# A change to a kernel

A Trainium2 kernel in Tile for eight cores. Each change is traced through the code before it is run; then its result is given, and at the end why.

## The inputs

From the reference program:

~~~python
kernel_name = 'mk_adj_preln_d1_adj_768_d8fa71'
_drawn_inputs = setup_float32
def setup_float32(seed: int = 0):
    np.random.seed(seed)
    _w = jnp.asarray
    def _rec_inputs():
        import jax
        import jax.numpy as jnp
        _gk = jax.random.key(0)
        x = -0.0004039 + 1 * jax.random.normal(jax.random.fold_in(_gk, 1), (128, 64, 768), jnp.float32)
        _w = (1.0 + jnp.arange(64, dtype=jnp.float32)) ** -0.5
        _w = _w / _w.mean()
        _pij = jnp.clip(0.125 * _w[:, None] * _w[None, :], 0.0, 1.0)
        _a = jax.random.uniform(jax.random.fold_in(_gk, 2), (128, 64, 64)) < _pij
        _af = _a.astype(jnp.float32)
        adj = _af
        return x, adj
    x, adj = _rec_inputs()
    def _L0_gnn_setup():
        import jax, jax.numpy as jnp
        import numpy as np
        B, S, H, L = (32, 512, 768, 2)
        def _layer_norm(z, a, b, eps=0.001):
            mu = jnp.mean(z, axis=-1, keepdims=True)
            sigma = jnp.std(z, axis=-1, keepdims=True, ddof=1)
            return (z - mu) / (sigma + eps) * a + b
        key = jax.random.key(0)
        ks = jax.random.split(key, 6)
        hidden_state = jax.random.normal(ks[0], (B, S, H), dtype=jnp.float32)
        adjacency_matrix = (jax.random.uniform(ks[1], (B, S, S)) < 0.2).astype(jnp.float32)
        W_left = 0.05 * jax.random.normal(ks[2], (L, H, H), dtype=jnp.float32)
        W_right = 0.05 * jax.random.normal(ks[3], (L, H, H), dtype=jnp.float32)
        W_lin = 0.05 * jax.random.normal(ks[4], (L, H, H), dtype=jnp.float32)
        b_lin = jnp.zeros((L, H), dtype=jnp.float32)
        ln_a = jnp.ones((L, H), dtype=jnp.float32)
        ln_b = jnp.zeros((L, H), dtype=jnp.float32)
        return {'hidden_state': hidden_state, 'adjacency_matrix': adjacency_matrix, 'W_left': W_left, 'W_right': W_right, 'W_lin': W_lin, 'b_lin': b_lin, 'ln_a': ln_a, 'ln_b': ln_b}
    _L0_gnn_all = _L0_gnn_setup()
    _L0_gnn_in = {k: v for k, v in _L0_gnn_all.items() if k in ('W_left', 'W_right', 'W_lin', 'b_lin', 'ln_a', 'ln_b', )}
    del _L0_gnn_all
    return {
        "x": x,
        "adj": adj,
        "L0_gnn_W_left": _L0_gnn_in["W_left"],
        "L0_gnn_W_right": _L0_gnn_in["W_right"],
        "L0_gnn_W_lin": _L0_gnn_in["W_lin"],
        "L0_gnn_b_lin": _L0_gnn_in["b_lin"],
        "L0_gnn_ln_a": _L0_gnn_in["ln_a"],
        "L0_gnn_ln_b": _L0_gnn_in["ln_b"],
    }
def setup_float32(seed=0):
    import zlib
    import numpy as np
    out = dict(_drawn_inputs(seed))
    spreads = {'L0_gnn_b_lin': (0.0, 0.1), 'L0_gnn_ln_a': (1.0, 0.2), 'L0_gnn_ln_b': (0.0, 0.1)}
    factors = {}
    for name, (base, spread) in spreads.items():
        noise = np.random.default_rng([zlib.crc32(name.encode()), seed]).standard_normal(out[name].shape)
        drawn = base * np.exp(spread * noise) if base else spread * noise
        out[name] = jnp.asarray(drawn.astype(out[name].dtype))
    for name, factor in factors.items():
        out[name] = (out[name] * factor).astype(out[name].dtype)
    return out
def setup_inputs():
    return {k: jnp.asarray(v).astype(jnp.bfloat16) for k, v in setup_float32(0).items()}
~~~

## The kernel

This version passes the check below.

~~~python
import math
from contextlib import ExitStack
import concourse.tile as tile
from concourse import bass, mybir
from concourse.libnrt import PhysicalAddress, logical_to_physical_core_id
from concourse.masks import make_identity
from concourse.kernels.custom_comms.operand import get_peer_info
FP32 = mybir.dt.float32
BF16 = mybir.dt.bfloat16
ACT = mybir.ActivationFunctionType
ALU = mybir.AluOpType
ENG = mybir.EngineType
P = 128
H = 768
HH = H // 2
C = H // P
S = 64
NT = 8
NARMS = 512
def input_shard_spec():
    return {
        "x": (("core_a", "core_b", "hbm"), None, None),
        "adj": (("core_a", "core_b", "hbm"), None, None),
    }
def _core(arm, rank):
    base = arm.logical - arm.logical % 8
    phys = logical_to_physical_core_id(base + rank, arm.node_id_4, trn_type="TRN2")
    return PhysicalAddress.from_phys(phys, node_id=arm.node_id_4)
def kernel(tc, ins, outs):
    nc = tc.nc
    W_l, W_r, W_n = ins["L0_gnn_W_left"], ins["L0_gnn_W_right"], ins["L0_gnn_W_lin"]
    b_lin, ln_a, ln_b = ins["L0_gnn_b_lin"], ins["L0_gnn_ln_a"], ins["L0_gnn_ln_b"]
    xf = ins["x"].rearrange("g s h -> (g s) h")
    adj = ins["adj"]
    outf = outs[0].rearrange("g s h -> (g s) h")
    inv_t = 1.0 / math.sqrt(H)
    with ExitStack() as es, ExitStack() as l0:
        def pool(name, bufs, stack=es, **k):
            return stack.enter_context(tc.tile_pool(name=name, bufs=bufs, **k))
        const = pool("const", 1)
        wpool = pool("w", 1)
        acts = pool("acts", 1)
        npool = pool("n", 2)
        work = pool("work", 2)
        opool = pool("o", 3)
        tailp = pool("tail", 1)
        small = pool("small", 8)
        spool = pool("sc", 2)
        ps_big = pool("psbig", 3, space=bass.MemoryType.PSUM)
        ps_sc = pool("pssc", 2, space=bass.MemoryType.PSUM)
        w0 = pool("w0", 1, l0)
        z0 = pool("z0", 3, l0)
        zz = pool("zz", 4, l0)
        xt = [acts.tile([P, H], BF16, name=f"x{t}") for t in range(NT)]
        hlt_ = [acts.tile([P, H + 2], BF16, name=f"hl{i}") for i in range(4)]
        bx = [acts.tile([P, H], BF16, name=f"bx{t}") for t in range(NT)]
        h0 = [w0.tile([P, C, P], BF16, name=f"h0_{t}") for t in range(NT)]
        h1 = [acts.tile([P, C, P], BF16, name=f"h1_{t}") for t in range(NT)]
        wl = [w0.tile([P, C, H], BF16, name="wl0"), wpool.tile([P, C, H], BF16, name="wl1")]
        wr = [w0.tile([P, C, H], BF16, name="wr0"), wpool.tile([P, C, H], BF16, name="wr1")]
        wT = [w0.tile([P, C, H], BF16, name="wT0"), wpool.tile([P, C, H], BF16, name="wT1")]
        def tr_tile():
            return ps_big.tile([P, 16, P], BF16, name="big")
        def load_x(t):
            nc.sync.dma_start(out=xt[t][:], in_=xf[t * P : (t + 1) * P, :])
        def load_w(w, src, l, cs=range(C)):
            for c in cs:
                nc.sync.dma_start(out=w[:, c, :], in_=src[l, c * P : (c + 1) * P, :])
        ident = const.tile([P, P], BF16, name="ident")
        make_identity(nc, ident[:])
        ones = const.tile([1, P], BF16, name="ones")
        nc.vector.memset(ones[:], 1.0)
        wsrc = const.tile([P, 512], BF16, name="wsrc")
        nc.vector.memset(wsrc[:], 0.0)
        mhalf = const.tile([P, 1], FP32, name="mhalf")
        phalf = const.tile([P, 1], FP32, name="phalf")
        nc.vector.memset(mhalf[:], -0.5)
        nc.vector.memset(phalf[:], 0.5)
        a1 = const.tile([P, H], BF16, name="a1")
        b1 = const.tile([P, H], BF16, name="b1")
        adj_n = const.tile([P, NT, S], BF16, name="adj_n")
        adj_c = const.tile([P, NT // 2, 2, S], BF16, name="adj_c")
        blin = [const.tile([P, H], BF16, name=f"blin{l}") for l in range(2)]
        ab = [w0.tile([P, H], BF16, name=f"ab{i}") for i in range(2)]
        load_x(0)
        for k in range(2):
            nc.sync.dma_start_transpose(
                out=wT[0][:, :, k * HH : (k + 1) * HH], in_=W_n[0, k * HH : (k + 1) * HH, :]
            )
            if k == 0:
                load_x(1)
        load_w(wl[0], W_l, 0, range(4))
        nc.sync.dma_start(out=blin[0][:], in_=b_lin[0, :].partition_broadcast(P))
        load_x(2)
        load_w(wl[0], W_l, 0, range(4, C))
        load_x(3)
        load_w(wr[0], W_r, 0)
        nc.sync.dma_start(out=adj_n[:], in_=adj.rearrange("(t g) i j -> (g i) t j", g=2))
        for u in range(2):
            for g in range(2):
                nc.sync.dma_start(
                    out=adj_c[u * S : (u + 1) * S, :, g, :],
                    in_=adj.rearrange("(v u g) i j -> u g i v j", u=2, g=2)[u, g],
                )
        nc.sync.dma_start(out=ab[0][:], in_=ln_a[0, :].partition_broadcast(P))
        nc.sync.dma_start(out=ab[1][:], in_=ln_b[0, :].partition_broadcast(P))
        for t in range(4, NT):
            load_x(t)
        nc.sync.dma_start(out=a1[:], in_=ln_a[1, :].partition_broadcast(P))
        nc.sync.dma_start(out=b1[:], in_=ln_b[1, :].partition_broadcast(P))
        nc.sync.dma_start(out=blin[1][:], in_=b_lin[1, :].partition_broadcast(P))
        pT = [const.tile([P, P], BF16, name=f"pT{i}") for i in range(4)]
        for p in pT:
            nc.gpsimd.memset(p[:], 0.0)
        for q in hlt_:
            nc.gpsimd.memset(q[:, H : H + 1], 1.0)
        mLR = const.tile([P, NT, 2, S], BF16, name="mLR")
        adjT = const.tile([P, NT, S], BF16, name="adjT")
        def prep_masks():
            tp = ps_sc.tile([P, 4, P], BF16, name="sc")
            for v in range(NT // 2):
                nc.tensor.transpose(tp[:, v, :], adj_c[:, v].rearrange("p g j -> p (g j)"), ident[:])
            nc.vector.tensor_copy(adjT[:], tp[:, :4].rearrange("p v (u i) -> p (v u) i", u=2))
            for g in range(2):
                rows = slice(g * S, (g + 1) * S)
                nc.gpsimd.affine_select(
                    out=mLR[rows, :, 0, :], in_=adjT[rows], pattern=[[0, NT], [-1, S]], compare_op=ALU.is_ge,
                    fill=0.0, base=0, channel_multiplier=1,
                )
                nc.gpsimd.affine_select(
                    out=mLR[rows, :, 1, :], in_=adj_n[rows], pattern=[[0, NT], [1, S]], compare_op=ALU.is_gt,
                    fill=0.0, base=0, channel_multiplier=-1,
                )
        def stats(src):
            st = small.tile([P, 2, 6], FP32, name="st")
            mv = small.tile([P, 2], FP32, name="mv")
            for k in range(2):
                nc.vector.bn_stats(st[:, k, :], src[:, k * HH : (k + 1) * HH])
            nc.vector.bn_aggr(mv[:], st[:])
            return mv
        xs = {}
        def x_stats(t):
            mv = stats(xt[t][:])
            ve = small.tile([P, 1], FP32, name="ve")
            nc.vector.tensor_scalar(ve[:], mv[:, 1:2], 1e-5, None, op0=ALU.add)
            rs = small.tile([P, 1], FP32, name="rs")
            nc.gpsimd.tensor_tensor(rs[:], ve[:], mhalf[:], op=ALU.pow)
            xs[t] = (mv, rs)
        def x_z(t):
            mv, rs = xs[t]
            z = z0.tile([P, H], BF16, name="zx")
            nc.vector.tensor_scalar(z[:], xt[t][:], mv[:, 0:1], rs[:], op0=ALU.subtract, op1=ALU.mult)
            xs[t] = z
        def x_tr(t):
            tp = tr_tile()
            for c in range(C):
                nc.tensor.transpose(tp[:, c, :], xs[t][:, c * P : (c + 1) * P], ident[:])
            nc.scalar.activation(h0[t][:], tp[:, :C], ACT.Relu)
        def x_bias(t):
            mv, rs = xs[t]
            nm = small.tile([P, 1], FP32, name="nmx")
            nc.vector.tensor_scalar(nm[:], mv[:, 0:1], rs[:], -1.0, op0=ALU.mult, op1=ALU.mult)
            xs[t] = (nm, rs)
        def x_dma(t):
            nm, rs = xs[t]
            zr = z0.tile([P, H], BF16, name="zr")
            nc.scalar.activation(zr[:], xt[t][:], ACT.Relu, bias=nm[:], scale=rs[:])
            nc.sync.dma_start_transpose(out=h0[t][:], in_=zr[:])
        def halves(ap):
            return ap.rearrange("p (k f) -> p k f", k=2)
        def proj(w, h, dst, ks=(0, 1), ps=None):
            if ps is None:
                ps = ps_big.tile([P, 2, 512], FP32, name="big")
            for hc in range(ks[0] * 3, ks[-1] * 3 + 3):
                o = ps[:, hc // 3, (hc % 3) * P : (hc % 3 + 1) * P]
                for oc in range(C):
                    nc.tensor.matmul(
                        o, lhsT=w[:, oc, hc * P : (hc + 1) * P], rhs=h[:, oc, :],
                        start=(oc == 0), stop=(oc == C - 1),
                    )
            if 1 in ks:
                nc.scalar.copy(halves(dst.rearrange("p c n -> p (c n)")), ps[:, :, :HH])
            return ps
        lps = {}
        def LIh(l, t, k):
            last = l == 1 and t == NT - 1
            if k == 0 or last:
                lps[l, t] = ps_big.tile([P, 2, 512], FP32, name="big")
            ps = lps[l, t]
            h = hsrc[l][t]
            for kc in range(C):
                nc.tensor.matmul(
                    ps[:, k, :HH], lhsT=h[:, kc, :], rhs=wT[l][:, kc, k * HH : (k + 1) * HH],
                    start=(kc == 0), stop=(kc == C - 1 and not last),
                )
            if last:
                nc.tensor.matmul(
                    ps[:, k, :HH], lhsT=ones[:], rhs=blin[l][0:1, k * HH : (k + 1) * HH], start=False, stop=True
                )
            if last:
                q = hlt_[t % 4]
                ks = slice(k * HH, (k + 1) * HH)
                nc.scalar.copy(q[:, ks], ps[:, k, :HH])
                hls[l, t] = q
            elif k == 1:
                q = hlt_[t % 4]
                nc.vector.tensor_tensor(halves(q[:, :H]), ps[:, :, :HH], halves(blin[l][:]), op=ALU.add)
                hls[l, t] = q
        def scores(hs, nns, t0, fill=None):
            n = len(hs)
            ps = ps_sc.tile([P, 2, P], FP32, name="sc")
            for i in range(n):
                for kc in range(C):
                    for g in range(2):
                        r = slice(g * S, (g + 1) * S)
                        nc.tensor.matmul(
                            ps[r, i, :], lhsT=hs[i][:, kc, r], rhs=nns[i][:, :, kc, r],
                            start=(kc == 0), stop=(kc == C - 1),
                        )
            pv = ps[:, :n, :].rearrange("p i (d s) -> p i d s", d=2)
            tb = spool.tile([P, 2, 2, S], FP32, name="tb")
            ta = spool.tile([P, 2, S], FP32, name="ta")
            te = spool.tile([P, 2, S], FP32, name="te")
            ts = slice(t0, t0 + n)
            nc.vector.tensor_tensor(tb[:, :n], pv, mLR[:, ts], op=ALU.mult)
            nc.vector.tensor_tensor(ta[:, :n], tb[:, :n, 0, :], tb[:, :n, 1, :], op=ALU.add)
            nc.scalar.activation(te[:, :n], ta[:, :n], ACT.Exp, scale=inv_t)
            if fill is not None:
                fill()
            for i in range(n):
                for g in range(2):
                    r = slice(g * S, (g + 1) * S)
                    nc.vector.tensor_tensor(pT[(t0 + i) % 4][r, r], te[r, i, :], adjT[r, t0 + i, :], op=ALU.mult)
        def attend(t, hlt):
            ps = ps_big.tile([P, 2, 512], FP32, name="big")
            p = pT[t % 4]
            nc.tensor.matmul(ps[:, 1, : HH + 1], lhsT=p[:], rhs=hlt[:, HH : H + 1], start=True, stop=True)
            nc.tensor.matmul(ps[:, 0, :HH], lhsT=p[:], rhs=hlt[:, :HH], start=True, stop=True)
            r = small.tile([P, 1], FP32, name="r")
            nc.vector.tensor_scalar(r[:], ps[:, 1, HH : HH + 1], 1e-10, None, op0=ALU.add)
            nc.vector.reciprocal(r[:], r[:])
            c = work.tile([P, H], BF16, name="c")
            nc.scalar.activation(halves(c[:]), ps[:, :, :HH], ACT.Identity, scale=r[:])
            return c
        def c_stats(c):
            mv = stats(c[:])
            sd = small.tile([P, 1], FP32, name="sd")
            nc.gpsimd.tensor_tensor(sd[:], mv[:, 1:2], phalf[:], op=ALU.pow)
            return mv, sd
        def inv_den(sd):
            ri = small.tile([P, 1], FP32, name="ri")
            nc.vector.tensor_scalar(ri[:], sd[:], math.sqrt(H / (H - 1.0)), 1e-3, op0=ALU.mult, op1=ALU.add)
            nc.vector.reciprocal(ri[:], ri[:])
            return ri
        zq = {}
        hls = {}
        nn = {}
        hsrc = [h0, h1]
        def LI(l, t):
            LIh(l, t, 0)
            LIh(l, t, 1)
        def NL(l, t):
            nn[l, t] = npool.tile([P, 2, C, P], BF16, name=f"nn{t % 2}")
            proj(wl[l], hsrc[l][t], nn[l, t][:, 0])
        def NLa(l, t):
            nn[l, t] = npool.tile([P, 2, C, P], BF16, name=f"nn{t % 2}")
            return proj(wl[l], hsrc[l][t], nn[l, t][:, 0], (0,))
        def NLb(l, t, ps):
            proj(wl[l], hsrc[l][t], nn[l, t][:, 0], (1,), ps)
        def NR(l, t):
            proj(wr[l], hsrc[l][t], nn[l, t][:, 1])
        def NRh(l, t, k, ps=None):
            return proj(wr[l], hsrc[l][t], nn[l, t][:, 1], (k,), ps)
        def SC(l, *g, fill=None):
            scores([hsrc[l][t] for t in g], [nn[l, t] for t in g], g[0], fill)
        def CT0(*g):
            cs = [attend(t, hls[0, t]) for t in g]
            st = [c_stats(c) for c in cs]
            t1s = []
            for t, c, (mv, sd) in zip(g, cs, st):
                t1 = z0.tile([P, H], BF16, name="t0")
                nc.vector.scalar_tensor_tensor(
                    t1[:], c[:], mv[:, 0:1], ab[0][:], op0=ALU.subtract, op1=ALU.mult
                )
                t1s.append(t1)
            for t, t1, (mv, sd) in zip(g, t1s, st):
                ri = inv_den(sd)
                z = zz.tile([P, H], BF16, name="z")
                nc.vector.scalar_tensor_tensor(z[:], t1[:], ri[:], ab[1][:], op0=ALU.mult, op1=ALU.add)
                zq[t] = z
        def h_tr(t):
            zr = z0.tile([P, H], BF16, name="zr")
            nc.scalar.activation(zr[:], zq[t][:], ACT.Relu)
            nc.sync.dma_start_transpose(out=h1[t][:], in_=zr[:])
        def add_bx(t):
            nc.gpsimd.tensor_tensor(bx[t][:], xt[t][:], b1[:], op=ALU.add)
        def warm(n):
            ps = ps_sc.tile([P, 512], FP32, name="sc")
            for i in range(n):
                nc.tensor.matmul(ps[:], lhsT=ident[:], rhs=wsrc[:], start=True, stop=True)
        with tc.manual_schedule(engines={ENG.PE, ENG.DVE, ENG.Activation, ENG.Pool}):
            x_stats(0)
            x_z(0)
            warm(9)
            x_tr(0)
            warm(2)
            x_stats(1)
            LIh(0, 0, 0)
            x_z(1)
            x_tr(1)
            LIh(0, 0, 1)
            nc.sync.dma_start_transpose(out=wT[1][:], in_=W_n[1, :, :])
            load_w(wl[1], W_l, 1)
            load_w(wr[1], W_r, 1)
            x_stats(2)
            LI(0, 1)
            x_z(2)
            x_stats(3)
            NL(0, 0)
            x_z(3)
            x_tr(2)
            NL(0, 1)
            LI(0, 2)
            prep_masks()
            x_tr(3)
            NR(0, 0)
            x_stats(4)
            x_bias(4)
            x_stats(5)
            x_bias(5)
            NR(0, 1)
            x_dma(4)
            x_dma(5)
            LI(0, 3)
            SC(0, 0, 1)
            for a, b, e, f in ((0, 1, 2, 3), (2, 3, 4, 5), (4, 5, 6, 7)):
                NL(0, e)
                if a == 2:
                    LIh(0, e, 1)
                elif a == 4:
                    LI(0, e)
                CT0(a, b)
                if a == 2:
                    x_stats(7)
                    x_bias(7)
                NL(0, f)
                if a == 2:
                    x_dma(6)
                NR(0, e)
                NR(0, f)
                if a == 2:
                    x_dma(7)
                if a > 0:
                    h_tr(a - 2)
                    LI(0, f)
                else:
                    LIh(0, 4, 0)
                SC(0, e, f)
                if a == 0:
                    x_stats(6)
                    x_bias(6)
                else:
                    h_tr(b - 2)
                for t in (a, b):
                    add_bx(t)
            NL(1, 0)
            LI(1, 0)
            CT0(6, 7)
            add_bx(6)
            add_bx(7)
            NL(1, 1)
            h_tr(4)
            NR(1, 0)
            h_tr(5)
            NR(1, 1)
            h_tr(6)
            LI(1, 1)
            h_tr(7)
            l0.close()
            recv = pool("recv", 1).tile([P, NT, 7, H], BF16, name="recv")
            with tc.collective(replica_groups=[list(range(8))], shared_outs=[recv[:]], sems=NT + 4) as cc:
                def exchange(t, parts, sems, nrow):
                    rows = [slice(g * P // nrow, (g + 1) * P // nrow) for g in range(nrow)]
                    pieces = [(o, cs, rs) for o, cs in parts for rs in rows]
                    for arm in tc.SwitchCoreId([ENG.Pool, ENG.SP], n=NARMS):
                        rank = arm.logical % 8
                        if rank == 0:
                            if t == 0:
                                cc.wait_entry_barrier(synchronizes=[])
                            total = sum(
                                get_peer_info(_core(arm, r), arm.pa).peer_dma_mask.bit_count() for r in range(1, 8)
                            )
                            for o, cs in parts:
                                nc.sync.dma_start(out=outf[t * P : (t + 1) * P, cs], in_=o[:])
                            for sem, (o, cs, rs) in zip(sems, pieces):
                                cc.wait_inc(cc.sems[sem], total, acquire=[recv[rs, t, :, cs]])
                                nc.sync.dma_start(
                                    out=outf[NT * P :, cs].rearrange("(r t p) h -> t p r h", r=7, p=P)[t, rs],
                                    in_=recv[rs, t, :, cs],
                                )
                        else:
                            dst = _core(arm, 0)
                            for sem, (o, cs, rs) in zip(sems, pieces):
                                cc.remote_dma(
                                    recv[rs, t, rank - 1, cs], o[rs, :], remote_sem=cc.sems[sem],
                                    pid=dst.pnc, routing_id=dst.rid,
                                    dma_engine_mask=get_peer_info(arm.pa, dst).peer_dma_mask,
                                )
                def send(t, o):
                    if t < 6:
                        exchange(t, [(o, slice(0, H))], [t], 1)
                    else:
                        exchange(t, [(o, slice(0, H))], [6, 7], 2)
                def emit(t, o, v):
                    nc.vector.tensor_tensor(o[:], v[:], xt[t][:], op=ALU.max)
                    send(t, o)
                def CTa(*g):
                    cs = [attend(t, hls[1, t]) for t in g]
                    return [(t, c, *c_stats(c)) for t, c in zip(g, cs)]
                def scale1(t, c, mv, sd):
                    t1 = work.tile([P, H], BF16, name="t1")
                    nc.vector.scalar_tensor_tensor(
                        t1[:], c[:], mv[:, 0:1], a1[:], op0=ALU.subtract, op1=ALU.mult
                    )
                    return t1
                def finish1v(t, t1, sd, ri=None):
                    if ri is None:
                        ri = inv_den(sd)
                    v = work.tile([P, H], BF16, name="v")
                    nc.vector.scalar_tensor_tensor(v[:], t1[:], ri[:], bx[t][:], op0=ALU.mult, op1=ALU.add)
                    return v
                def finish1(t, t1, sd):
                    emit(t, opool.tile([P, H], BF16, name="o"), finish1v(t, t1, sd))
                def put(t, v):
                    emit(t, opool.tile([P, H], BF16, name="o"), v)
                def CTv(t):
                    ((_, c, mv, sd),) = CTa(t)
                    return finish1v(t, scale1(t, c, mv, sd), sd)
                def CT1(*g):
                    for t, c, mv, sd in CTa(*g):
                        finish1(t, scale1(t, c, mv, sd), sd)
                def CTlast(t, mid):
                    ps = [ps_big.tile([P, 2, 512], FP32, name="big") for k in range(2)]
                    p = pT[t % 4]
                    q = hls[1, t]
                    nc.tensor.matmul(ps[0][:, 1, 0:1], lhsT=p[:], rhs=q[:, H : H + 1], start=True, stop=True)
                    nc.tensor.matmul(ps[0][:, 0, :HH], lhsT=p[:], rhs=q[:, :HH], start=True, stop=True)
                    nc.tensor.matmul(ps[1][:, 0, :HH], lhsT=p[:], rhs=q[:, HH:H], start=True, stop=True)
                    r = small.tile([P, 1], FP32, name="r")
                    nc.vector.tensor_scalar(r[:], ps[0][:, 1, 0:1], 1e-10, None, op0=ALU.add)
                    nc.vector.reciprocal(r[:], r[:])
                    mid()
                    c = [tailp.tile([P, HH], BF16, name=f"c_{k}") for k in range(2)]
                    st = small.tile([P, 2, 6], FP32, name="st")
                    mv = small.tile([P, 2], FP32, name="mv")
                    nc.scalar.activation(c[0][:], ps[0][:, 0, :HH], ACT.Identity, scale=r[:])
                    nc.scalar.activation(c[1][:], ps[1][:, 0, :HH], ACT.Identity, scale=r[:])
                    for k in range(2):
                        nc.vector.bn_stats(st[:, k, :], c[k][:])
                    nc.vector.bn_aggr(mv[:], st[:])
                    sd = small.tile([P, 1], FP32, name="sd")
                    nc.gpsimd.tensor_tensor(sd[:], mv[:, 1:2], phalf[:], op=ALU.pow)
                    t1 = [tailp.tile([P, HH], BF16, name=f"t1_{k}") for k in range(2)]
                    cols = [slice(k * HH, (k + 1) * HH) for k in range(2)]
                    for k in range(2):
                        nc.vector.scalar_tensor_tensor(
                            t1[k][:], c[k][:], mv[:, 0:1], a1[:, cols[k]], op0=ALU.subtract, op1=ALU.mult
                        )
                    ri = inv_den(sd)
                    v = [tailp.tile([P, HH], BF16, name=f"v_{k}") for k in range(2)]
                    o = [tailp.tile([P, HH], BF16, name=f"o_{k}") for k in range(2)]
                    nc.scalar.activation(t1[1][:], t1[1][:], ACT.Identity, scale=ri[:])
                    nc.vector.scalar_tensor_tensor(
                        v[0][:], t1[0][:], ri[:], bx[t][:, cols[0]], op0=ALU.mult, op1=ALU.add
                    )
                    nc.vector.tensor_tensor(o[0][:], v[0][:], xt[t][:, cols[0]], op=ALU.max)
                    nc.vector.tensor_tensor(v[1][:], t1[1][:], bx[t][:, cols[1]], op=ALU.add)
                    nc.vector.tensor_tensor(o[1][:], v[1][:], xt[t][:, cols[1]], op=ALU.max)
                    exchange(t, list(zip(o, cols)), range(8, 12), 2)
                SC(1, 0, 1)
                NL(1, 2)
                LI(1, 2)
                CT1(0, 1)
                NL(1, 3)
                NR(1, 2)
                NR(1, 3)
                LI(1, 3)
                SC(1, 2, 3)
                NL(1, 4)
                LI(1, 4)
                p2, p3 = CTa(2, 3)
                t2 = scale1(*p2)
                ri = {}
                def rinv(t, sd):
                    def f():
                        ri[t] = inv_den(sd)
                    return f
                NR(1, 4)
                LIh(1, 5, 0)
                SC(1, 4, fill=rinv(2, p2[3]))
                v2 = finish1v(2, t2, None, ri[2])
                LIh(1, 5, 1)
                put(2, v2)
                NL(1, 5)
                c4 = attend(4, hls[1, 4])
                put(3, finish1v(3, scale1(*p3), p3[3]))
                mv4, sd4 = c_stats(c4)
                t4 = scale1(4, c4, mv4, sd4)
                NR(1, 5)
                LIh(1, 6, 0)
                SC(1, 5, fill=rinv(4, sd4))
                LIh(1, 6, 1)
                v4 = finish1v(4, t4, None, ri[4])
                NL(1, 6)
                c5 = attend(5, hls[1, 5])
                put(4, v4)
                mv5, sd5 = c_stats(c5)
                p5 = (5, c5, mv5, sd5)
                t5 = scale1(*p5)
                NR(1, 6)
                pl = NLa(1, 7)
                r5 = []
                SC(1, 6, fill=lambda: r5.append(inv_den(p5[3])))
                NLb(1, 7, pl)
                v5 = finish1v(5, t5, None, r5[0])
                c6 = attend(6, hls[1, 6])
                put(5, v5)
                mv6, sd6 = c_stats(c6)
                t6 = scale1(6, c6, mv6, sd6)
                NR(1, 7)
                LIh(1, 7, 0)
                v6 = [tailp.tile([P, HH], BF16, name=f"w{k}") for k in range(2)]
                o6 = [tailp.tile([P, HH], BF16, name=f"q{k}") for k in range(2)]
                cols6 = [slice(k * HH, (k + 1) * HH) for k in range(2)]
                r6 = []
                def half6(k):
                    if k == 0:
                        r6.append(inv_den(sd6))
                    nc.vector.scalar_tensor_tensor(
                        v6[k][:], t6[:, cols6[k]], r6[0][:], bx[6][:, cols6[k]], op0=ALU.mult, op1=ALU.add
                    )
                    if k == 1:
                        nc.vector.tensor_tensor(o6[1][:], v6[1][:], xt[6][:, cols6[1]], op=ALU.max)
                SC(1, 7, fill=lambda: half6(0))
                nc.vector.tensor_tensor(o6[0][:], v6[0][:], xt[6][:, cols6[0]], op=ALU.max)
                LIh(1, 7, 1)
                half6(1)
                exchange(6, list(zip(o6, cols6)), [6, 7], 1)
                CTlast(7, lambda: None)
~~~

## The check

Each version is built for the chip and then run in the instruction-level simulator with its race detector on. The run must end, and the outputs must be finite and agree with the reference within bounds. A version can fail by a data race, a semaphore race, a deadlock, NaN or inf, wrong values, a read of memory that it has not written, or a refusal by the build. The simulator fills memory that was never written with NaN and refuses most reads of bytes that still belong to an earlier tile. Tile gives a tile its slot at its first write; tiles of one tag take their slots in the order in which the code first writes them, while other ready work may be reordered; a deadlock over slots is found when the kernel is built. The race detector takes semaphore waits and drains, with what follows from them, as order. Queue order serves between TensorE's matmuls and transposes, except in the row-tile case below; on another engine it does not order a compute instruction's write after an earlier compute instruction's read, whatever the distance. It also counts as data races, when nothing orders them, two engines on one PSUM bank and 32-partition quadrant, reads included; two matmuls from different row tiles of one tiling mode into one bank and quadrant; and two Pool instructions in which different Q7 cores both read or both write the same 16 partitions, the cores being counted from each operand's start partition. A wait on an engine's compute instruction covers its earlier compute instructions. Most reads of SBUF or PSUM bytes last written under another tensor's name are refused, padding included.

## Change 1, to the kernel above

~~~diff
--- before.py
+++ after.py
@@ -141,10 +141,8 @@
         xs = {}
         def x_stats(t):
             mv = stats(xt[t][:])
-            ve = small.tile([P, 1], FP32, name="ve")
-            nc.vector.tensor_scalar(ve[:], mv[:, 1:2], 1e-5, None, op0=ALU.add)
             rs = small.tile([P, 1], FP32, name="rs")
-            nc.gpsimd.tensor_tensor(rs[:], ve[:], mhalf[:], op=ALU.pow)
+            nc.gpsimd.tensor_scalar(rs[:], mv[:, 1:2], 1e-5, -0.5, op0=ALU.add, op1=ALU.pow)
             xs[t] = (mv, rs)
         def x_z(t):
             mv, rs = xs[t]
@@ -155,7 +153,11 @@
             tp = tr_tile()
             for c in range(C):
                 nc.tensor.transpose(tp[:, c, :], xs[t][:, c * P : (c + 1) * P], ident[:])
-            nc.scalar.activation(h0[t][:], tp[:, :C], ACT.Relu)
+            if t == 0:
+                nc.scalar.activation(h0[t][:, :3], tp[:, :3], ACT.Relu)
+                nc.vector.tensor_scalar(h0[t][:, 3:], tp[:, 3:C], 0.0, None, op0=ALU.max)
+            else:
+                nc.scalar.activation(h0[t][:], tp[:, :C], ACT.Relu)
         def x_bias(t):
             mv, rs = xs[t]
             nm = small.tile([P, 1], FP32, name="nmx")
~~~

### Trace

1. The diff, in order.
 - `x_stats`: tag `ve` in pool `small` goes, with the VectorE add that wrote it. The Pool `tensor_tensor` with `mhalf` becomes one Pool `tensor_scalar` from `mv[:, 1:2]` to `rs`, with immediates 1e-5 and -0.5.
 - `x_tr`: for t == 0, ScalarE writes `h0[0][:, :3]` from `tp[:, :3]` and VectorE writes `h0[0][:, 3:]` from `tp[:, 3:C]`. Other t keep the old line.

2. Operands of the Pool instruction. `mv` is `small.tile([P, 2], FP32)` and `rs` is `small.tile([P, 1], FP32)`, both in SBUF, so the ban on Pool touching PSUM is not engaged. Input [128, 1] and output [128, 1] agree. The kernel already runs `ALU.pow` on Pool, in the `phalf` line of `c_stats`. Whether the two-op form with `pow` second is accepted on Pool is not spelled out; the Trainium skill does not say. Add followed by pow gives (var + 1e-5)^-0.5, the value that `ve` and `mhalf` gave before. With x near unit variance the base is about 1, so no NaN arises.

3. Who writes `mv[:, 1:2]` before Pool reads it? `nc.vector.bn_aggr(mv[:], st[:])` writes both columns under that name. This is a VectorE to Pool dependency through one tile, so Tile gives it a semaphore wait; formerly the wait was on `ve`. The consumer `x_z` reads `rs` on VectorE and waits for Pool, as does `x_bias`. In `x_dma`, ScalarE reads `rs` through `scale=rs[:]`.

4. Q7 cores and neighbours. Around the first call the Pool stream holds `make_identity`, the memsets of `pT` and `hlt_`, then the pow. The operands of the pow start at partition 0, so core k takes partitions 16k to 16k+15 for both `mv` and `rs`. The `affine_select` calls touch other tiles, but with g = 1 their operands start at partition 64, so there different cores do meet the same 16 partitions, as they already did beside the old pow in the kernel that passes.

5. Slots in `small`. Tag `rs` keeps 8 buffers and is first written for t = 0, 1, 2, 3, 4, 5, 6, 7 in that order: eight tiles, so no reuse. Tag `mv` has 8 buffers and is also used by `c_stats`; for t = 0 its readers are now Pool and `x_z`, both issued before any ninth `mv`. In the trips with `CT0`, `x_stats(7)` comes after `CT0(2, 3)`. By then `mv` has seen x 0–5, c 0, 1, x 6, c 2, 3, x 7. The ninth write takes the slot of x 0, whose readers are long past. The memory for `ve` is freed. `mhalf` is still written, just unread.

6. Bounds and banks in `x_tr(0)`. `tr_tile` is [128, 16, 128] BF16, 4096 bytes per partition, two banks. Columns c = 0..5 occupy bytes 0 to 1535, all in the first bank. ScalarE reads bytes 0–767 and VectorE reads 768–1535. Both are reads by different engines on one bank, all four quadrants.

7. Does anything order those two reads? Neither depends on the other by data: outputs `h0[0][:, :3]` and `h0[0][:, 3:]` are disjoint. The Trainium skill's PSUM page counts a ScalarE read with a VectorE read on one bank and quadrant as a collision, disjoint columns included. Tile's tracker, however, serializes any same-bank pair of two engines within one tensor, and both reads are of `tp`. `manual_schedule` fixes engine order; nothing printed switches the tracking off. So the VectorE `tensor_scalar` carries a wait on the ScalarE activation.

8. Does that wait close a cycle? VectorE order is `x_stats(0)`, `x_z(0)`, relu half, `x_stats(1)`, `x_z(1)`. The relu half needs PE transposes, which need `z` from `x_z(0)` and `warm(9)`, which needs `wsrc` and `ident`. It also needs ScalarE's half, which needs only the transposes. `warm(2)` waits on none of it. The chain is acyclic, and VectorE merely stalls longer before `x_stats(1)`.

9. Legality and values of the VectorE half. PSUM BF16 read at byte 768 is element-aligned; it is a single PSUM input. The output is SBUF BF16, [128, 3, 128] on both sides since C = 6. Max with 0.0 is Relu. `LIh(0, 0, 0)` reads `h[:, kc, :]` for kc = 0..5, so its matmuls wait on both writers. `NL(0, 0)` and `NR(0, 0)` follow on PE. The `big` slot is released after both readers.

10. Weighing. No certain fault remains. The riskiest access is the VectorE read of `tp[:, 3:C]` beside ScalarE's read of `tp[:, :3]` in one bank, closed by Tile's same-bank serialization within that tile. A smaller risk is the Pool two-op `pow` being refused. The forecast is that the version passes; if not, a PSUM bank conflict would most likely come first.

Verdict before the run: it passes the check (chance of passing: 85 in 100).

### Result

The version was refused by the build.

~~~text
AssertionError: tensor_scalar on nc.gpsimd: op0=add and op1=pow must each be one of bypass, add, subtract, mult, max, min, is_equal, is_gt, is_ge, is_le, is_lt, the Pool engine's TENSOR_SCALAR op set (neuron-cc: NCC_IXCG966 "Instruction engine check failed (Pool)"; a bit-vector op pair is a Vector-engine-only form there, NCC_IBIR766). not_equal and the bit-vector ops run on nc.vector.tensor_scalar; divide, pow, mod and abs_max on neither engine's tensor_scalar
~~~

## Trying a fix

Steps 2 and 10 of the trace named the risk, and it is the fault: the build refuses `nc.gpsimd.tensor_scalar` with op0=add and op1=pow in `x_stats`, since pow is outside the Pool TENSOR_SCALAR op set and on neither engine's `tensor_scalar`. The power has to go through Pool `tensor_tensor` with `mhalf`.

~~~diff
--- before.py
+++ after.py
@@ -143,5 +143,7 @@
             mv = stats(xt[t][:])
             rs = small.tile([P, 1], FP32, name="rs")
-            nc.gpsimd.tensor_scalar(rs[:], mv[:, 1:2], 1e-5, -0.5, op0=ALU.add, op1=ALU.pow)
+            ve = small.tile([P, 1], FP32, name="ve")
+            nc.gpsimd.tensor_scalar(ve[:], mv[:, 1:2], 1e-5, None, op0=ALU.add)
+            nc.gpsimd.tensor_tensor(rs[:], ve[:], mhalf[:], op=ALU.pow)
             xs[t] = (mv, rs)
         def x_z(t):
~~~

The add is in the op set that the message lists, and `tensor_tensor` with pow and `mhalf` is the form that passed before. The statistics stay off VectorE as the change wanted. Both Pool instructions start at partition 0, so each Q7 core keeps its own partitions. Tag `ve` returns with the space it had. What remains is the split relu of `x_tr(0)`, two readers of one PSUM bank, which Tile should serialize, and a single-op form on Pool. Chance of passing: 87 in 100.

The patched version passed the check.

The patched version passed in the simulator and was not run on a chip. The patch cures the refusal. It gives up the fusion into one instruction and the drop of `ve`; the epsilon add stays off VectorE, and the split ReLU passes with it. "The statistics stay off VectorE" is false: `nc.vector.bn_stats` and `nc.vector.bn_aggr` remain there. "Has to go through Pool `tensor_tensor`" is too strong: the message bars only `tensor_scalar`.

## Why change 1 failed

The deciding rule comes from the message: each operation of a Pool `tensor_scalar` must belong to that instruction form's own set, and one legal operation does not carry the other. Before the change the form protected these lines: the addition ran alone as a VectorE `tensor_scalar` into `ve`, and the power was a Pool `tensor_tensor` against a constant tile, as in `c_stats`.

On a chip. The build refuses this version, so no program exists and nothing reaches a chip.

The trace in hindsight. Step 2 met the deciding line and passed over it. It took `ALU.pow` in `c_stats` as support, though that is `tensor_tensor`, a different instruction from `tensor_scalar`. It admitted that acceptance of the two-op form was open and then went on to the arithmetic; step 10 ranked the refusal below a bank conflict that step 7 had already closed. Its sentence "No certain fault remains" is false, since the operation pair is refused whatever the data.

What the printed code offered was a pattern: every Pool power in the kernel before the change is a `tensor_tensor` against a tile filled with -0.5 or 0.5, while its `tensor_scalar` calls use add, mult and subtract, all on VectorE. Two constant tiles kept only as exponents hint that the immediate form is unavailable, though the exact set is printed only in the message.

Step 5's count holds: through `x_stats(7)` the `mv` writes are x 0–5, c 0, 1, x 6, c 2, 3, x 7, so the ninth write is that of `x_stats(6)`, and it takes the slot of x 0.

The refusal did not concern the split ReLU that steps 6 to 9 cleared. The patched version keeps it and passes, which agrees with their conclusion that the two reads of `tp` are ordered and that the wait closes no cycle.

To carry over. When a change writes a Pool `tensor_scalar`, by fusing two instructions or otherwise, check each operation that it uses as `op0` or `op1` against that instruction's own operation set; that `pow` is accepted in a Pool `tensor_tensor` says nothing about `tensor_scalar`.
